# A change to a kernel

A Trainium2 kernel in Tile for eight cores. Each change is traced through the code before it is run; then its result is given, and at the end why.

## The inputs

From the reference program:

~~~python
kernel_name = 'mk_adj_resnorm_d2_adj_r2_e395fe'
~~~

The reference program's inputs, by name, type and shape, before any split over the cores:

~~~text
x: bfloat16 [4096, 128]
adj: bfloat16 [4096, 4096]
L0_gnn_W1: bfloat16 [128, 128]
L0_gnn_f1: bfloat16 [4096]
L0_gnn_W2: bfloat16 [128, 128]
L0_gnn_f2: bfloat16 [4096]
L1_gnn_W1: bfloat16 [128, 128]
L1_gnn_W2: bfloat16 [128, 128]
L1_gnn_Wf: bfloat16 [128, 128]
~~~

## The kernel

This version passes the check below.

~~~python
import concourse.bass as bass
import concourse.tile as tile
from concourse import mybir
from concourse.masks import make_identity
BF = mybir.dt.bfloat16
F32 = mybir.dt.float32
AF = mybir.ActivationFunctionType
ALU = mybir.AluOpType
ET = mybir.EngineType
GROUPS = [list(range(8))]
R = 8
T = 4
P = 128
BANK = 2048
def input_shard_spec():
    sh = ("core_a", "core_b", "hbm")
    return {
        "adj": (sh, None),
        "L0_gnn_f1": (sh,),
        "L0_gnn_f2": (sh,),
    }
def kernel(tc, ins, outs):
    nc = tc.nc
    out = outs[0]
    adj = ins["adj"]
    x = ins["x"]
    with (
        tc.sbuf_pool(name="sb", bufs=1) as sb,
        tc.psum_pool(name="pacc", bufs=1) as pacc,
        tc.psum_pool(name="psm", bufs=1) as psm,
        tc.psum_pool(name="flex", bufs=1) as flex,
    ):
        ident = sb.tile([P, P], BF, name="ident")
        make_identity(nc, ident[:])
        anp = {}
        adj_v = adj[:, :].rearrange("(q t) j -> q t j", t=T)
        xs = [sb.tile([P, 2, T, P], BF, name=f"xs{g}") for g in range(4)]
        xv = x[:, :].rearrange("(r p t) d -> p r t d", r=R, t=T)
        W = {}
        f = {}
        xo = sb.tile([P, T, P], BF, name="xo")
        def load_a(t0, t1, g0, g1):
            a = sb.tile([P, t1 - t0, 1024 * (g1 - g0)], BF, name=f"an{t0}_{g0}")
            nc.sync.dma_start(out=a[:], in_=adj_v[:, t0:t1, 1024 * g0 : 1024 * g1])
            for t in range(t0, t1):
                for g in range(g0, g1):
                    anp[t, g] = a[:, t - t0, 1024 * (g - g0) : 1024 * (g - g0 + 1)]
        def load_x(g):
            nc.sync.dma_start(out=xs[g][:], in_=xv[:, 2 * g : 2 * g + 2])
        def load_w(n):
            W[n] = sb.tile([P, P], BF, name=n)
            nc.sync.dma_start(out=W[n][:], in_=ins[n][:, :])
        def load_f(n):
            f[n] = sb.tile([P, T], BF, name=n)
            nc.sync.dma_start(out=f[n][:], in_=ins[n][:].rearrange("(p t) -> p t", t=T))
        wt = sb.tile([P, 512], BF, name="wt")
        nc.vector.memset(wt[:], 0.0)
        with tc.manual_schedule(engines={ET.SP}):
            for g in range(4):
                load_a(0, 1, g, g + 1)
                load_a(1, 2, g, g + 1)
                load_x(g)
                load_a(2, 3, g, g + 1)
                if g < 2:
                    load_a(3, 4, g, g + 1)
                if g == 2:
                    load_w("L0_gnn_W1")
                    load_f("L0_gnn_f1")
            for g in range(2, 4):
                load_a(3, 4, g, g + 1)
            load_w("L0_gnn_W2")
            load_f("L0_gnn_f2")
            load_w("L1_gnn_W1")
            load_w("L1_gnn_W2")
            load_w("L1_gnn_Wf")
            pid = nc.sync.partition_id()
            nc.sync.dma_start(out=xo[:], in_=x[bass.ds(pid * 512, 512), :].rearrange("(p t) d -> p t d", t=T))
        epst = sb.tile([P, 1], F32, name="epst")
        nc.vector.memset(epst[:], 1e-5)
        mh = sb.tile([P, 2], F32, name="mh")
        nc.vector.memset(mh[:], -0.5)
        AT = sb.tile([P, T, R * T, P], BF, name="AT")
        S = [[sb.tile([P, R, P], BF, name=f"S{k}_{t}") for t in range(T)] for k in range(3)]
        XN = [sb.tile([P, R, P], BF, name=f"XN{t}") for t in range(T)]
        XT = [sb.tile([P, R, P], BF, name=f"XT{t}") for t in range(T)]
        OG = [sb.tile([P, R, 2 * P], BF, name="OG0")] + [sb.tile([p, R, 2 * P], BF, name=f"OG{k}") for k, p in ((1, 64), (2, 32), (3, 32))]
        shared = [s[:] for k in S for s in k] + [s[:] for s in XN + XT + OG]
        def slot(k, shape, name):
            if k < 2:
                return pacc.tile(shape, F32, tag=f"a{k}", name=name)
            return flex.tile(shape, F32, name=name, offset=BANK * (5 - k))
        def acc_tile(c, shape, name):
            return slot((1, 2, 3, 0)[c], shape, name)
        nsm = [0]
        def small(name, shape=(P, P), k=None):
            if k is None:
                k = nsm[0] % 2
                nsm[0] += 1
            return psm.tile(list(shape), F32, tag=f"s{k}", name=name)
        with (
            tc.collective(replica_groups=GROUPS, shared_outs=shared, sems=len(shared)) as cc,
            tc.manual_schedule(engines={ET.PE, ET.Activation, ET.Pool, ET.DVE}),
        ):
            wps = small("wps", [P, 512], 0)
            for _ in range(6):
                nc.tensor.matmul(wps[:], lhsT=wt[:, 0:P], rhs=wt[:], start=True, stop=True)
            nsem = [0]
            def gather(dst, src, pat="R p f -> S p R f"):
                k = nsem[0]
                nsem[0] += 1
                inc = cc.remote_dma_broadcast_einops(dst[:], src, remote_sem=cc.sems[k], repeat=pat,
                                                     sizes={"c": 2} if "c" in pat else None)
                cc.wait_inc(cc.sems[k], inc, acquire=[dst[:]])
            acc1 = {}
            npt = [0]
            def trans(t, g):
                i = npt[0]
                npt[0] += 1
                pt = flex.tile([P, 8, P], BF, name=f"pt{i}", offset=BANK * (i % 3))
                for k in range(8):
                    h, tt = k // 4, k % 4
                    nc.tensor.transpose(pt[:, k, :], anp[t, g][:, 512 * h + tt : 512 * (h + 1) : T], ident[:])
                dst = AT[:, t, 8 * g : 8 * g + 8, :]
                if i % 2 == 0:
                    nc.vector.tensor_copy(dst, pt[:])
                else:
                    nc.scalar.copy(dst, pt[:])
            def m1(t, g):
                if g == 0:
                    acc1[t] = small("acc1_3", k=1) if t == 3 else slot(t, [P, P], f"acc1_{t}")
                for k in range(8):
                    kt = 8 * g + k
                    nc.tensor.matmul(acc1[t][:], lhsT=xs[g][:, k // 4, k % 4, :], rhs=AT[:, t, kt, :],
                                     start=(kt == 0), stop=(kt == 31))
            def fin_a(a, name, relu=False, dve=False):
                b = sb.tile([P, P], BF, name=name + "b")
                if dve:
                    nc.vector.tensor_copy(b[:], a[:])
                elif relu:
                    nc.scalar.activation(b[:], a[:], AF.Relu)
                else:
                    nc.scalar.copy(b[:], a[:])
                return b
            def fin_b(b, w, name, dst, fb=None, k=None, act=False):
                ps = small(name + "p", k=k)[:]
                nc.tensor.matmul(ps, lhsT=b[:], rhs=w, start=True, stop=True)
                s = sb.tile([P, P], BF, name=name + "s")
                if act:
                    nc.scalar.activation(s[:], ps, AF.Copy, scale=fb)
                elif fb is not None:
                    nc.vector.tensor_scalar_mul(s[:], ps, fb)
                else:
                    nc.vector.tensor_copy(s[:], ps)
                gather(dst, s[:])
            def fin1b(b, t):
                fin_b(b, W["L0_gnn_W1"][:], f"f1_{t}", S[0][t], fb=f1f[:, t : t + 1], k=0, act=t == 0)
            def fin2b(b, t):
                fin_b(b, W["L0_gnn_W2"][:], f"f2_{t}", S[1][t])
            def blk(a, src, k, c, natural, start, stop):
                for r in range(R):
                    kt = 4 * r + k
                    st = start and r == 0
                    sp = stop and r == R - 1
                    if natural:
                        nc.tensor.matmul(a[:], lhsT=AT[:, c, kt, :], rhs=src[k][:, r, :], start=st, stop=sp)
                    else:
                        nc.tensor.matmul(a[:], lhsT=src[k][:, r, :], rhs=AT[:, c, kt, :], start=st, stop=sp)
            acc2, acc3, acc4 = {}, {}, {}
            def b2(k, c):
                if k == 0:
                    acc2[c] = acc_tile(c, [P, P], f"acc2_{c}")
                blk(acc2[c], S[0], k, c, False, k == 0, k == 3)
            def b3(k, c):
                if k == 0:
                    acc3[c] = acc_tile(c, [P, P], f"acc3_{c}")
                blk(acc3[c], S[1], k, c, True, k == 0, k == 3)
            def b4(k, c):
                if k == 0:
                    acc4[c] = acc_tile(c, [P, P], f"acc4_{c}")
                    nc.tensor.matmul(acc4[c][:], lhsT=ident[:], rhs=xo[:, c, :], start=True, stop=False)
                blk(acc4[c], S[2], k, c, True, False, k == 3)
            fb = {}
            f1f = sb.tile([P, T], F32, name="f1f")
            units = [(t, g) for g in range(4) for t in range(4 if g < 2 else 3)] + [(3, 2), (3, 3)]
            nu = len(units)
            for i in range(nu + 2):
                if i < nu:
                    trans(*units[i])
                if i == 12:
                    nc.gpsimd.tensor_copy(f1f[:], f["L0_gnn_f1"][:])
                if i >= 2:
                    t, g = units[i - 2]
                    if g == 3 and t in (1, 2):
                        fin1b(fb[t - 1], t - 1)
                    m1(t, g)
                    if g == 3:
                        fb[t] = fin_a(acc1[t], f"f1_{t}", dve=t in (0, 2))
                if i == nu:
                    fin1b(fb[2], 2)
            b2(0, 0)
            fin1b(fb[3], 3)
            b2(1, 0)
            for k, c in [(0, 1), (1, 1), (2, 0), (2, 1), (3, 0)]:
                b2(k, c)
            h = {}
            h[0] = fin_a(acc2[0], "f2_0", relu=True)
            b2(3, 1)
            h[1] = fin_a(acc2[1], "f2_1", relu=True)
            fin2b(h[0], 0)
            b2(0, 2)
            fin2b(h[1], 1)
            for k in range(1, 4):
                b2(k, 2)
            h[2] = fin_a(acc2[2], "f2_2", relu=True)
            b2(0, 3)
            fin2b(h[2], 2)
            for k in range(1, 4):
                b2(k, 3)
            h[3] = fin_a(acc2[3], "f2_3", relu=True)
            def fin3(t):
                s = sb.tile([P, P], BF, name=f"f3_{t}s")
                nc.vector.tensor_tensor(
                    out=s[:], in0=acc3[t][:], in1=f["L0_gnn_f2"][:, t : t + 1].to_broadcast([P, P]), op=ALU.mult)
                gather(S[2][t], s[:])
            b3(0, 0)
            fin2b(h[3], 3)
            for k, c in [(1, 0), (0, 1), (1, 1), (2, 0), (2, 1), (3, 0)]:
                b3(k, c)
            fin3(0)
            b3(3, 1)
            fin3(1)
            for k in range(4):
                b3(k, 2)
            fin3(2)
            for k in range(4):
                b3(k, 3)
            fin3(3)
            G = sb.tile([P, P], BF, name="G")
            pg = small("pg")[:]
            nc.tensor.matmul(pg, lhsT=W["L1_gnn_W1"][:], rhs=W["L1_gnn_W2"][:], start=True, stop=True)
            nc.vector.tensor_copy(G[:], pg)
            WfT = sb.tile([P, P], BF, name="WfT")
            pw = small("pw")[:]
            nc.tensor.matmul(pw, lhsT=W["L1_gnn_Wf"][:], rhs=ident[:], start=True, stop=True)
            wst = sb.tile([P, 6], F32, name="wst")
            wmv = sb.tile([P, 2], F32, name="wmv")
            nc.vector.bn_stats(wst[:], pw)
            nc.vector.bn_aggr(wmv[:], wst[:])
            nc.vector.tensor_scalar_sub(WfT[:], pw, wmv[:, 0:1])
            WfI = sb.tile([P, P], BF, name="WfI")
            identc = sb.tile([P, P], F32, name="identc")
            nc.vector.tensor_scalar_add(identc[:], ident[:], -1.0 / P)
            wfc = sb.tile([P, P], F32, name="wfc")
            nc.vector.tensor_scalar_sub(wfc[:], pw, wmv[:, 0:1])
            nc.vector.tensor_tensor(out=WfI[:], in0=wfc[:], in1=identc[:], op=ALU.add)
            dummy = sb.tile([P, 1], F32, name="dummy")
            nc.scalar.activation(dummy[:], epst[:], AF.Tanh)
            def ln_stats(y, name, act):
                st = sb.tile([P, 6], F32, name=name + "st")
                mv = sb.tile([P, 2], F32, name=name + "mv")
                ve = sb.tile([P, 1], F32, name=name + "ve")
                rs = sb.tile([P, 1], F32, name=name + "rs")
                nc.vector.bn_stats(st[:], y)
                nc.vector.bn_aggr(mv[:], st[:])
                if act:
                    nc.scalar.activation(ve[:], mv[:, 1:2], AF.Sqrt, bias=epst[:])
                    nc.vector.reciprocal(rs[:], ve[:])
                else:
                    nc.vector.tensor_scalar_add(ve[:], mv[:, 1:2], 1e-5)
                    nc.gpsimd.tensor_tensor(out=rs[:], in0=ve[:], in1=mh[:, 0:1], op=ALU.pow)
                return mv, rs
            x1 = sb.tile([P, T, P], BF, name="x1")
            x1T = [sb.tile([P, P], BF, name=f"x1T{t}") for t in range(T)]
            qT = [sb.tile([P, 2, P], BF, name=f"qT{k}") for k in range(2)]
            x1Tq = sb.tile([P, 2, P], BF, name="x1Tq")
            lns = {}
            def fin4s(t):
                lns[t] = ln_stats(acc4[t][:], f"ln1_{t}", False)
            def fin4n(t):
                mv, rs = lns[t]
                nc.vector.tensor_scalar(x1[:, t, :], acc4[t][:], mv[:, 0:1], rs[:], op0=ALU.subtract, op1=ALU.mult)
            def copy(t, dst, src):
                if t >= 2:
                    nc.vector.tensor_copy(dst, src)
                else:
                    nc.scalar.copy(dst, src)
            def fin4x(t):
                pxt = small(f"pxt{t}")[:]
                nc.tensor.matmul(pxt, lhsT=x1[:, t, :], rhs=ident[:], start=True, stop=True)
                copy(t, x1T[t][:], pxt)
                gather(XT[t], x1T[t][:])
            def fin4q(t):
                pq = small(f"pq{t}")[:]
                nc.tensor.matmul(pq, lhsT=G[:], rhs=x1T[t][:], start=True, stop=True)
                nc.vector.tensor_copy(qT[t // 2][:, t % 2, :], pq)
            def fin4w(t):
                px = small(f"px{t}")[:]
                nc.tensor.matmul(px, lhsT=x1T[t][:], rhs=WfT[:], start=True, stop=True)
                xw = sb.tile([P, P], BF, name=f"xw{t}")
                copy(t, xw[:], px)
                gather(XN[t], xw[:])
            nz = [0]
            work = []
            blocks = [(0, 2, 0, 128), (2, 2, 0, 64), (2, 2, 64, 64)]
            for b in range(3):
                nk = 4 if b == 0 else 8
                gs = [(k, r0, nk) for k in range(T) for r0 in range(0, R, nk)]
                if b == 2:
                    gs[-1:] = [(3, 0, 4), (3, 4, 4)]
                for i, (k, r0, n) in enumerate(gs):
                    work.append((b, k, r0, n, i == 0, i == len(gs) - 1))
            zs = {}
            pps = {}
            accs = {}
            ov = out[:, :].rearrange("(r p t) d -> p r t d", r=R, t=T)
            def zgroup(i):
                b, k, r0, nk, first, last = work[i]
                c0, nch, q0, nq = blocks[b]
                if b == 2 and nk == 4:
                    z = small(f"z{i}", [P, nk, nch, nq])
                else:
                    z = flex.tile([P, nk, nch, nq], F32, name=f"z{i}", offset=2 * BANK * (i % 2))
                rhs = qT[c0 // 2][:, :, q0 : q0 + nq]
                if b == 2:
                    rhs = rhs.rearrange("p c (h q) -> p h c q", h=2)
                for n in range(nk):
                    dst = z[:, n, :, :]
                    if b == 2:
                        dst = dst.rearrange("p c q -> p (c q)").rearrange("p (h c q) -> p h c q", h=2, c=2)
                    nc.tensor.matmul(dst, lhsT=XT[k][:, r0 + n, :], rhs=rhs, start=True, stop=True)
                th = sb.tile([P, nk, nch, nq], BF, tag=f"th{i % 4}", name=f"th_{i}")
                nc.scalar.activation(th[:], z[:], AF.Tanh, scale=-0.5)
                zs[i] = th
            def mask(i):
                b, k, r0, nk, first, last = work[i]
                c0, nch, q0, nq = blocks[b]
                pp = sb.tile([P, nk, nch, nq], BF, tag=f"pp{i % 5}", name=f"pp_{i}")
                kt0 = 4 * r0 + k
                at = AT[:, c0 : c0 + nch, kt0 : kt0 + 4 * (nk - 1) + 1 : 4, q0 : q0 + nq]
                if b < 2:
                    o, z = (v[:].rearrange("p n c q -> p c n q") for v in (pp, zs[i]))
                else:
                    at = at.rearrange("p c n (h q) -> p n h c q", h=2)
                    o, z = (v[:].rearrange("p n c q -> p n (c q)").rearrange("p n (h c q) -> p n h c q", h=2, c=2)
                            for v in (pp, zs[i]))
                nc.vector.tensor_tensor(out=o, in0=z, in1=at, op=ALU.mult)
                pps[i] = pp
            def parts(b):
                return (0, 1) if b == 0 else (0,)
            def acc_start(b):
                a = accs[b] = pacc.tile([P, len(parts(b)), P], F32, tag=f"a{1 - b % 2}", name=f"acc5_{b}")
                if b == 0:
                    nc.tensor.matmul(a[:], lhsT=wt[:, 0:P], rhs=wt[:, 0 : 2 * P], start=True, stop=False)
                for c in parts(b):
                    lhs = x1T[c][:] if b == 0 else x1Tq[:, b - 1, :]
                    nc.tensor.matmul(a[:, c, :], lhsT=lhs, rhs=WfI[:], start=b > 0, stop=False)
            def acc_step(i):
                b, k, r0, nk, first, last = work[i]
                if first:
                    acc_start(b)
                for n in range(nk):
                    for c in parts(b):
                        pp = pps[i][:, n, c, :] if b == 0 else pps[i][:, n, :, :].rearrange("p c q -> p (c q)")
                        nc.tensor.matmul(accs[b][:, c, :], lhsT=pp, rhs=XN[k][:, r0 + n, :],
                                         start=False, stop=last and n == nk - 1 and c == parts(b)[-1])
                if last:
                    return b
            def fin5_stats(b):
                n = len(parts(b))
                st = sb.tile([P, n, 6], F32, name=f"ln2st{b}")
                mv = sb.tile([P, n, 2], F32, name=f"ln2mv{b}")
                ve = sb.tile([P, n], F32, name=f"ln2ve{b}")
                rs = sb.tile([P, n], F32, name=f"ln2rs{b}")
                for c in parts(b):
                    nc.vector.bn_stats(st[:, c, :], accs[b][:, c, :])
                for c in parts(b):
                    nc.vector.bn_aggr(mv[:, c, :], st[:, c, :])
                nc.vector.tensor_scalar_add(ve[:], mv[:, :, 1], 1e-5)
                nc.gpsimd.tensor_tensor(out=rs[:], in0=ve[:], in1=mh[:, 0:n], op=ALU.pow)
                ob = sb.tile([P, n * P], BF, name=f"ob{b}")
                for _ in range((2, 3)[b]):
                    yield
                for c in parts(b):
                    nc.vector.tensor_scalar(ob[:, c * P : (c + 1) * P], accs[b][:, c, :], mv[:, c, 0:1], rs[:, c : c + 1],
                                            op0=ALU.subtract, op1=ALU.mult)
                fin5_out(b, ob)
            def fin5_last(b):
                y = accs[b][:, 0, :]
                sq = sb.tile([P, P], BF, name="sq")
                ss = small("ss")[:, 0:1]
                sd = sb.tile([P, 1], F32, name="sd")
                rs = sb.tile([P, 1], F32, name="rs5")
                ob = sb.tile([P, P], BF, name=f"ob{b}")
                nc.scalar.activation(sq[:], y, AF.Square, accum_out=ss)
                nc.scalar.activation(sd[:], ss, AF.Sqrt, scale=1.0 / P, bias=epst[:])
                store(1)
                nc.vector.reciprocal(rs[:], sd[:])
                nc.vector.tensor_tensor(out=ob[:], in0=y, in1=rs[:].to_broadcast([P, P]), op=ALU.mult)
                fin5_out(b, ob)
            def fin5_out(b, ob):
                if b == 0:
                    gather(OG[0], ob[:])
                    store(0)
                elif b == 1:
                    gather(OG[1], ob[:], pat="R (c q) d -> S q R (c d)")
                else:
                    for h in range(2):
                        gather(OG[2 + h], ob[64 * h : 64 * h + 64, :], pat="R (c q) d -> S q R (c d)")
                    store(2)
                    store(3)
            def store(k):
                c0, q0, nq = ((0, 0, 128), (2, 0, 64), (2, 64, 32), (2, 96, 32))[k]
                eng = nc.scalar if k in (1, 3) else nc.sync
                eng.dma_start(out=ov[q0 : q0 + nq, :, c0 : c0 + 2, :],
                              in_=OG[k][:].rearrange("p r (c d) -> p r c d", c=2))
            for k, c in [(0, 0), (1, 0), (2, 0), (0, 1), (3, 0)]:
                b4(k, c)
            fin4s(0)
            b4(1, 1)
            b4(2, 1)
            fin4n(0)
            b4(3, 1)
            fin4s(1)
            b4(0, 2)
            fin4x(0)
            b4(1, 2)
            fin4q(0)
            fin4w(0)
            b4(2, 2)
            fin4n(1)
            b4(3, 2)
            fin4x(1)
            fin4s(2)
            b4(0, 3)
            fin4q(1)
            fin4w(1)
            b4(1, 3)
            zgroup(0)
            fin4n(2)
            b4(2, 3)
            fin4x(2)
            zgroup(1)
            mask(0)
            b4(3, 3)
            fin4q(2)
            fin4w(2)
            fin4s(3)
            mask(1)
            fin4n(3)
            LAG = 2
            n = len(work)
            fins = []
            for i in range(2, n + LAG):
                if i < n - 2:
                    zgroup(i)
                if i == n - 3:
                    zgroup(n - 2)
                    zgroup(n - 1)
                if i < n and i != 3:
                    mask(i)
                for gen in list(fins):
                    if next(gen, 0) == 0:
                        fins.remove(gen)
                if i == n - 1:
                    nc.scalar.activation(dummy[:], epst[:], AF.Sqrt)
                b = acc_step(i - LAG)
                if i == 3:
                    fin4x(3)
                    mask(3)
                if i == 4:
                    fin4q(3)
                    fin4w(3)
                    for bb in range(2):
                        for c in range(2):
                            dst = x1Tq[:, bb, 64 * c : 64 * c + 64] if bb == 0 else x1Tq[:, bb, :].rearrange(
                                "p (h c q) -> p c h q", h=2, c=2)[:, c]
                            src = x1T[2 + c][:, 64 * bb : 64 * bb + 64]
                            nc.gpsimd.tensor_copy(dst, src if bb == 0 else src.rearrange("p (h q) -> p h q", h=2))
                if b is not None and b < 2:
                    fins.append(fin5_stats(b))
                    next(fins[-1])
            fin5_last(2)
~~~

## The check

Each version is built for the chip and then run in the instruction-level simulator with its race detector on. The run must end, and the outputs must be finite and agree with the reference within bounds. A version can fail by a data race, a semaphore race, a deadlock, NaN or inf, wrong values, a read of memory that it has not written, or a refusal by the build. The simulator fills memory that was never written with NaN and refuses most reads of bytes that still belong to an earlier tile. Tile gives a tile its slot at its first write; tiles of one tag take their slots in the order in which the code first writes them, while other ready work may be reordered; a deadlock over slots is found when the kernel is built.

## Change 1, to the kernel above

~~~diff
--- before.py
+++ after.py
@@ -83,7 +83,7 @@
         S = [[sb.tile([P, R, P], BF, name=f"S{k}_{t}") for t in range(T)] for k in range(3)]
         XN = [sb.tile([P, R, P], BF, name=f"XN{t}") for t in range(T)]
         XT = [sb.tile([P, R, P], BF, name=f"XT{t}") for t in range(T)]
-        OG = [sb.tile([P, R, 2 * P], BF, name="OG0")] + [sb.tile([p, R, 2 * P], BF, name=f"OG{k}") for k, p in ((1, 64), (2, 32), (3, 32))]
+        OG = [sb.tile([p, R, 2 * P], BF, name=f"OG{k}") for k, p in enumerate((64, 64, 64, 32, 32))]
         shared = [s[:] for k in S for s in k] + [s[:] for s in XN + XT + OG]
         def slot(k, shape, name):
             if k < 2:
@@ -272,7 +272,7 @@
             x1 = sb.tile([P, T, P], BF, name="x1")
             x1T = [sb.tile([P, P], BF, name=f"x1T{t}") for t in range(T)]
             qT = [sb.tile([P, 2, P], BF, name=f"qT{k}") for k in range(2)]
-            x1Tq = sb.tile([P, 2, P], BF, name="x1Tq")
+            x1Tq = [sb.tile([P, P], BF, name=f"x1Tq{b}") for b in range(4)]
             lns = {}
             def fin4s(t):
                 lns[t] = ln_stats(acc4[t][:], f"ln1_{t}", False)
@@ -301,91 +301,72 @@
                 gather(XN[t], xw[:])
             nz = [0]
             work = []
-            blocks = [(0, 2, 0, 128), (2, 2, 0, 64), (2, 2, 64, 64)]
-            for b in range(3):
-                nk = 4 if b == 0 else 8
-                gs = [(k, r0, nk) for k in range(T) for r0 in range(0, R, nk)]
-                if b == 2:
-                    gs[-1:] = [(3, 0, 4), (3, 4, 4)]
-                for i, (k, r0, n) in enumerate(gs):
-                    work.append((b, k, r0, n, i == 0, i == len(gs) - 1))
+            order = [(b, k, 0, 8) for k in range(T) for b in range(2)] + [(2, k, 0, 8) for k in range(T)]
+            order += [(3, k, 0, 8) for k in range(3)] + [(3, 3, 0, 4), (3, 3, 4, 4)]
+            for b, k, r0, nk in order:
+                work.append((b, k, r0, nk, k == 0, k == 3 and r0 + nk == R))
+            def flat(b, ap):
+                if b < 3:
+                    return ap.rearrange("p n (c q) -> p c n q", c=2)
+                return ap.rearrange("p n (h c q) -> p n h c q", h=2, c=2)
             zs = {}
             pps = {}
             accs = {}
             ov = out[:, :].rearrange("(r p t) d -> p r t d", r=R, t=T)
             def zgroup(i):
                 b, k, r0, nk, first, last = work[i]
-                c0, nch, q0, nq = blocks[b]
-                if b == 2 and nk == 4:
-                    z = small(f"z{i}", [P, nk, nch, nq])
-                else:
-                    z = flex.tile([P, nk, nch, nq], F32, name=f"z{i}", offset=2 * BANK * (i % 2))
-                rhs = qT[c0 // 2][:, :, q0 : q0 + nq]
-                if b == 2:
+                if nk == 4:
+                    z = small(f"z{i}", [P, nk, P])
+                else:
+                    z = flex.tile([P, nk, P], F32, name=f"z{i}", offset=2 * BANK * (i % 2))
+                q0 = 64 * (b % 2)
+                rhs = qT[b // 2][:, :, q0 : q0 + 64]
+                if b == 3:
                     rhs = rhs.rearrange("p c (h q) -> p h c q", h=2)
                 for n in range(nk):
-                    dst = z[:, n, :, :]
-                    if b == 2:
-                        dst = dst.rearrange("p c q -> p (c q)").rearrange("p (h c q) -> p h c q", h=2, c=2)
+                    dst = z[:, n, :]
+                    dst = dst.rearrange("p (h c q) -> p h c q", h=2, c=2) if b == 3 else dst.rearrange("p (c q) -> p c q", c=2)
                     nc.tensor.matmul(dst, lhsT=XT[k][:, r0 + n, :], rhs=rhs, start=True, stop=True)
-                th = sb.tile([P, nk, nch, nq], BF, tag=f"th{i % 4}", name=f"th_{i}")
+                th = sb.tile([P, nk, P], BF, tag=f"th{i % 4}", name=f"th_{i}")
                 nc.scalar.activation(th[:], z[:], AF.Tanh, scale=-0.5)
                 zs[i] = th
             def mask(i):
                 b, k, r0, nk, first, last = work[i]
-                c0, nch, q0, nq = blocks[b]
-                pp = sb.tile([P, nk, nch, nq], BF, tag=f"pp{i % 5}", name=f"pp_{i}")
+                pp = sb.tile([P, nk, P], BF, tag=f"pp{i % 5}", name=f"pp_{i}")
                 kt0 = 4 * r0 + k
-                at = AT[:, c0 : c0 + nch, kt0 : kt0 + 4 * (nk - 1) + 1 : 4, q0 : q0 + nq]
-                if b < 2:
-                    o, z = (v[:].rearrange("p n c q -> p c n q") for v in (pp, zs[i]))
-                else:
+                c0, q0 = 2 * (b // 2), 64 * (b % 2)
+                at = AT[:, c0 : c0 + 2, kt0 : kt0 + 4 * (nk - 1) + 1 : 4, q0 : q0 + 64]
+                if b == 3:
                     at = at.rearrange("p c n (h q) -> p n h c q", h=2)
-                    o, z = (v[:].rearrange("p n c q -> p n (c q)").rearrange("p n (h c q) -> p n h c q", h=2, c=2)
-                            for v in (pp, zs[i]))
-                nc.vector.tensor_tensor(out=o, in0=z, in1=at, op=ALU.mult)
+                nc.vector.tensor_tensor(out=flat(b, pp[:]), in0=flat(b, zs[i][:]), in1=at, op=ALU.mult)
                 pps[i] = pp
-            def parts(b):
-                return (0, 1) if b == 0 else (0,)
-            def acc_start(b):
-                a = accs[b] = pacc.tile([P, len(parts(b)), P], F32, tag=f"a{1 - b % 2}", name=f"acc5_{b}")
-                if b == 0:
-                    nc.tensor.matmul(a[:], lhsT=wt[:, 0:P], rhs=wt[:, 0 : 2 * P], start=True, stop=False)
-                for c in parts(b):
-                    lhs = x1T[c][:] if b == 0 else x1Tq[:, b - 1, :]
-                    nc.tensor.matmul(a[:, c, :], lhsT=lhs, rhs=WfI[:], start=b > 0, stop=False)
+            def residual(b):
+                for c in range(2):
+                    src = x1T[2 * (b // 2) + c][:, 64 * (b % 2) : 64 * (b % 2) + 64]
+                    dst = x1Tq[b][:, 64 * c : 64 * c + 64]
+                    if b == 3:
+                        src = src.rearrange("p (h q) -> p h q", h=2)
+                        dst = x1Tq[b][:].rearrange("p (h c q) -> p c h q", h=2, c=2)[:, c]
+                    nc.gpsimd.tensor_copy(dst, src)
             def acc_step(i):
                 b, k, r0, nk, first, last = work[i]
                 if first:
-                    acc_start(b)
+                    accs[b] = pacc.tile([P, P], F32, tag=f"a{1 - b % 2}", name=f"acc5_{b}")
+                    nc.tensor.matmul(accs[b][:], lhsT=x1Tq[b][:], rhs=WfI[:], start=True, stop=False)
                 for n in range(nk):
-                    for c in parts(b):
-                        pp = pps[i][:, n, c, :] if b == 0 else pps[i][:, n, :, :].rearrange("p c q -> p (c q)")
-                        nc.tensor.matmul(accs[b][:, c, :], lhsT=pp, rhs=XN[k][:, r0 + n, :],
-                                         start=False, stop=last and n == nk - 1 and c == parts(b)[-1])
+                    nc.tensor.matmul(accs[b][:], lhsT=pps[i][:, n, :], rhs=XN[k][:, r0 + n, :],
+                                     start=False, stop=last and n == nk - 1)
                 if last:
                     return b
-            def fin5_stats(b):
-                n = len(parts(b))
-                st = sb.tile([P, n, 6], F32, name=f"ln2st{b}")
-                mv = sb.tile([P, n, 2], F32, name=f"ln2mv{b}")
-                ve = sb.tile([P, n], F32, name=f"ln2ve{b}")
-                rs = sb.tile([P, n], F32, name=f"ln2rs{b}")
-                for c in parts(b):
-                    nc.vector.bn_stats(st[:, c, :], accs[b][:, c, :])
-                for c in parts(b):
-                    nc.vector.bn_aggr(mv[:, c, :], st[:, c, :])
-                nc.vector.tensor_scalar_add(ve[:], mv[:, :, 1], 1e-5)
-                nc.gpsimd.tensor_tensor(out=rs[:], in0=ve[:], in1=mh[:, 0:n], op=ALU.pow)
-                ob = sb.tile([P, n * P], BF, name=f"ob{b}")
-                for _ in range((2, 3)[b]):
+            def fin5(b):
+                mv, rs = ln_stats(accs[b][:], f"ln2_{b}", False)
+                for _ in range(3 if b == 2 else 2):
                     yield
-                for c in parts(b):
-                    nc.vector.tensor_scalar(ob[:, c * P : (c + 1) * P], accs[b][:, c, :], mv[:, c, 0:1], rs[:, c : c + 1],
-                                            op0=ALU.subtract, op1=ALU.mult)
+                ob = sb.tile([P, P], BF, name=f"ob{b}")
+                nc.vector.tensor_scalar(ob[:], accs[b][:], mv[:, 0:1], rs[:], op0=ALU.subtract, op1=ALU.mult)
                 fin5_out(b, ob)
             def fin5_last(b):
-                y = accs[b][:, 0, :]
+                y = accs[b][:]
                 sq = sb.tile([P, P], BF, name="sq")
                 ss = small("ss")[:, 0:1]
                 sd = sb.tile([P, 1], F32, name="sd")
@@ -393,24 +374,21 @@
                 ob = sb.tile([P, P], BF, name=f"ob{b}")
                 nc.scalar.activation(sq[:], y, AF.Square, accum_out=ss)
                 nc.scalar.activation(sd[:], ss, AF.Sqrt, scale=1.0 / P, bias=epst[:])
-                store(1)
                 nc.vector.reciprocal(rs[:], sd[:])
                 nc.vector.tensor_tensor(out=ob[:], in0=y, in1=rs[:].to_broadcast([P, P]), op=ALU.mult)
                 fin5_out(b, ob)
             def fin5_out(b, ob):
-                if b == 0:
-                    gather(OG[0], ob[:])
-                    store(0)
-                elif b == 1:
-                    gather(OG[1], ob[:], pat="R (c q) d -> S q R (c d)")
+                if b < 3:
+                    gather(OG[b], ob[:], pat="R (c q) d -> S q R (c d)")
+                    store(b)
                 else:
                     for h in range(2):
-                        gather(OG[2 + h], ob[64 * h : 64 * h + 64, :], pat="R (c q) d -> S q R (c d)")
-                    store(2)
+                        gather(OG[3 + h], ob[64 * h : 64 * h + 64, :], pat="R (c q) d -> S q R (c d)")
                     store(3)
+                    store(4)
             def store(k):
-                c0, q0, nq = ((0, 0, 128), (2, 0, 64), (2, 64, 32), (2, 96, 32))[k]
-                eng = nc.scalar if k in (1, 3) else nc.sync
+                c0, q0, nq = ((0, 0, 64), (0, 64, 64), (2, 0, 64), (2, 64, 32), (2, 96, 32))[k]
+                eng = nc.scalar if k == 4 else nc.sync
                 eng.dma_start(out=ov[q0 : q0 + nq, :, c0 : c0 + 2, :],
                               in_=OG[k][:].rearrange("p r (c d) -> p r c d", c=2))
             for k, c in [(0, 0), (1, 0), (2, 0), (0, 1), (3, 0)]:
@@ -434,6 +412,8 @@
             b4(0, 3)
             fin4q(1)
             fin4w(1)
+            residual(0)
+            residual(1)
             b4(1, 3)
             zgroup(0)
             fin4n(2)
@@ -470,13 +450,9 @@
                 if i == 4:
                     fin4q(3)
                     fin4w(3)
-                    for bb in range(2):
-                        for c in range(2):
-                            dst = x1Tq[:, bb, 64 * c : 64 * c + 64] if bb == 0 else x1Tq[:, bb, :].rearrange(
-                                "p (h c q) -> p c h q", h=2, c=2)[:, c]
-                            src = x1T[2 + c][:, 64 * bb : 64 * bb + 64]
-                            nc.gpsimd.tensor_copy(dst, src if bb == 0 else src.rearrange("p (h q) -> p h q", h=2))
-                if b is not None and b < 2:
-                    fins.append(fin5_stats(b))
+                    for bb in range(2, 4):
+                        residual(bb)
+                if b is not None and b < 3:
+                    fins.append(fin5(b))
                     next(fins[-1])
-            fin5_last(2)
+            fin5_last(3)
~~~

### Trace

1. The hunks in order.
 - `OG`: four tiles (128, 64, 32, 32 partitions) become five (64, 64, 64, 32, 32); `shared` and `sems=len(shared)` follow.
 - `x1Tq`: one [P,2,P] tile becomes four [P,P] tiles.
 - `work`: built from `order`; blocks 0..3 of 64 local rows by two chunks, with blocks 0 and 1 interleaved over k.
 - `zgroup`, `mask`, `flat`: z, th and pp become [P,nk,P], in the same flex offsets and the same th/pp tags.
 - `acc_step`: one [P,P] accumulator per block, tag `a{1 - b % 2}`; the zero matmul goes.
 - `fin5`, `fin5_last`, `fin5_out`, `store`: per-block LayerNorm, five gathers, five stores; `store(1)` leaves `fin5_last`.
 - Call sites: `residual(0)`, `residual(1)` after `fin4w(1)`; `residual(2)`, `residual(3)` at i == 4; `fin5` for b < 3.

2. Semaphore count. `shared` holds 12 S, 4 XN, 4 XT and 5 OG: 25. Gathers: fin1b 4, fin2b 4, fin3 4, fin4x 4, fin4w 4, then three from blocks 0..2 and two from block 3: 25. The last index used is 24, inside `cc.sems`. No index is used twice, since `nsem[0] += 1` follows each read.

3. The work list. `order` gives (0,0),(1,0),(0,1),(1,1),(0,2),(1,2),(0,3),(1,3) as items 0..7, then b=2 as 8..11, b=3 with k 0..2 as 12..14, and two half groups at 15 and 16. So n = 17, as before (8+4+5). `first` is k == 0: items 0, 1, 8, 12, one per block. `last` needs k == 3 and r0 + nk == 8: items 6, 7, 11, 16; item 15 ends at 4 and is not last. Each block receives all 4 × 8 source tiles.

4. z shapes. For nk = 8, z is 8·128·4 = 4096 B, two banks at offset 0 or 4096, the old size. For nk = 4 it is 2048 B, one psm bank. `z[:, n, :]` covers 512 B and stays inside one bank. For b < 3 dst is [P,2,64] and rhs `qT[b // 2][:, :, q0 : q0 + 64]` is [P,2,64]. For b = 3 both are [P,2,2,32] as h,c,q.

5. Mask shapes. For b < 3, `at` is [P,2,8,64] and `flat` gives "p c n q", also [P,2,8,64]. For b = 3, `at` is p n h c q and `flat` gives the same, with nk 8 or 4. Column m of pp is therefore c·64+q for blocks 0..2, and h·64+c·32+q for block 3, in th, pp and z alike.

6. Does the residual agree with that column order? For b < 3, `dst = x1Tq[b][:, 64 * c : 64 * c + 64]` takes 64 columns of x1T[2·(b//2)+c] at 64·(b%2). For b = 3, `(h c q) -> p c h q` sliced at c gives [P,2,32], matching the source [P,2,32]. Both c passes fill all 128 columns. These are SBUF-to-SBUF copies on GpSimd, which has no PSUM access but needs none here.

7. Are the residual's inputs written first? `residual(0)` and `residual(1)` read x1T[0] and x1T[1], written by `fin4x(0)` and `fin4x(1)` above them. Blocks 2 and 3 read x1T[2] (before the loop) and x1T[3] (`fin4x(3)` at i = 3) at i = 4. The first readers are acc_step(0) at i = 2, acc_step(1) at i = 3, acc_step(8) at i = 10 and acc_step(12) at i = 14. Every write precedes its read in the code, so Tile tracks the dependence.

8. Are the gathered operands ready? qT[0] is complete after `fin4q(1)`, before `zgroup(0)`. XT[3] is gathered at i = 3 and first read by zgroup(6). XN[2] is sent before the loop and read by acc_step(4) at i = 6; XN[3] is sent at i = 4 and read by acc_step(6) at i = 8. qT[1] is finished at i = 4 and first needed by zgroup(8). No use precedes its producer.

9. Accumulator slots. acc5_0 takes a1, last held by acc4[0], whose final reader is `fin4n(0)`. acc5_1 now opens at i = 3 rather than after block 0, and takes a0, held by acc4[3]. Can that lock? `fin4n(3)` is emitted on DVE before the loop and needs only `b4(3, 3)` and its statistics, all earlier in code. `fin4x(3)` follows acc_step(1) on PE but produces nothing acc_step(1) needs. It closes at `fin4n(3)`.

10. Two groups open at once. Blocks 0 and 1 accumulate alternately with `start=True` on each one's first matmul. The Trainium skill's PSUM page says `first_mm` clears written-bits over the output's bank and quadrants; a0 and a1 are separate tiles in separate banks, so neither clears the other. The removed zero matmul served two slices in one bank, which no longer exist.

11. Reuse of a1 by acc5_2 is the tightest spot. acc_step(6) at i = 8 returns 0; `next` emits the statistics and stops at yield one. At i = 9 it stops at yield two. At i = 10 the `fins` loop runs before `b = acc_step(i - LAG)`, so the final `tensor_scalar` reading acc5_0 is emitted before acc_step(8) opens acc5_2. That DVE read waits for mask(10) ahead of it, whose z is earlier on PE: no cycle.

12. The other generators. fin5(1) starts at i = 9 and ends at i = 11; a0 is reopened at i = 14. fin5(2) starts at i = 13, with three yields through i = 15, and ends at i = 16, before the loop's last trip at i = 18. `next(gen, 0)` returns None at a yield, and None == 0 is false, so no generator is dropped early; `list(fins)` makes removal safe.

13. th and pp rotation. th15 (tag 3) follows th_11 and th16 (tag 0) follows th_12; masks 11 and 12 precede i = 14. pp_i returns after five masks and is consumed two trips later. Both sizes remain 2048 B per full group.

14. Outputs. The gather pattern with c = 2 maps 128 rows to 64 partitions for OG[0..2], and 64 rows to 32 for OG[3], OG[4]. Store regions are chunks 0–1 rows 0–63 and 64–127, then chunks 2–3 rows 0–63, 64–95 and 96–127: disjoint and complete. Each store follows its gather's `acquire=[dst[:]]`. Moving `store(1)` drops no wait. The body of `wait_inc` is not shown; five distinct semaphores and destinations are what the printed lines give.

15. Space. OG adds 4096 B and x1Tq 512 B per partition. Large terms: an 32768, AT 32768, S 24576, XN+XT 16384, OG 20480, th+pp 18432, xs 8192, the rest about 17 KB, near 171 KB in all against roughly 208 KiB. PSUM stays at 2+2+4 banks.

16. Names. `blocks`, `parts`, `acc_start` and `fin5_stats` have no remaining user; `ln2_{b}` gives distinct tile names.

17. Nothing found survives. The riskiest new access is acc5_2's first write into a1 at i = 10, closed by the `fins` loop standing above `b = acc_step(i - LAG)`. The forecast is a pass.

Verdict before the run: it passes the check (chance of passing: 91 in 100).

### Result

The version passed the check.

## Why change 1 passed

A near version read memory that it had not written, or went out of bounds:

~~~text
concourse.bass_interp.WorkerFailure: Worker process crashed during simulation: 1 (exit code 1), 2 (exit code 1), 3 (exit code 1), 4 (exit code 1), 5 (exit code 1), 6 (exit code 1), 7 (exit code 1), 8 (exit code 1)
Worker 1 raised RuntimeError: Attempt to read data for sbuf tensor XT3_198 (id: 58) accessed memory that's uninitialized
(The other workers' errors are in this exception's `raised`, and on stderr.)
~~~

From that version to this one:

~~~diff
--- before.py
+++ after.py
@@ -302,10 +302,8 @@
             nz = [0]
             work = []
-            for b in range(4):
-                gs = [(k, 0, 8) for k in range(T)]
-                if b == 3:
-                    gs[-1:] = [(3, 0, 4), (3, 4, 4)]
-                for i, (k, r0, n) in enumerate(gs):
-                    work.append((b, k, r0, n, i == 0, i == len(gs) - 1))
+            order = [(b, k, 0, 8) for k in range(T) for b in range(2)] + [(2, k, 0, 8) for k in range(T)]
+            order += [(3, k, 0, 8) for k in range(3)] + [(3, 3, 0, 4), (3, 3, 4, 4)]
+            for b, k, r0, nk in order:
+                work.append((b, k, r0, nk, k == 0, k == 3 and r0 + nk == R))
             def flat(b, ap):
                 if b < 3:
@@ -416,4 +414,5 @@
             fin4w(1)
             residual(0)
+            residual(1)
             b4(1, 3)
             zgroup(0)
@@ -452,5 +451,5 @@
                     fin4q(3)
                     fin4w(3)
-                    for bb in range(1, 4):
+                    for bb in range(2, 4):
                         residual(bb)
                 if b is not None and b < 3:
~~~

The place where the near version broke is the first use of `XT[3]`. It is filled by `gather(XT[t], x1T[t][:])` inside `fin4x(3)`. The loop calls that at `if i == 3:`, after that trip's `zgroup(i)` and `acc_step`.

Any work item with k = 3 must therefore have an index above 3. The line `order = [(b, k, 0, 8) for k in range(T) for b in range(2)]` interleaves blocks 0 and 1. Items 0 to 5 have k = 0, 0, 1, 1, 2, 2, and the first k = 3 item is number 6, read by `zgroup(6)` at i = 6, three trips after the gather was issued. `acquire=[dst[:]]` then makes that later read wait for the count.

The near version built the list block by block with `gs = [(k, 0, 8) for k in range(T)]`, so item 3 was (0, 3). `zgroup(3)` at i = 3 read `XT[3][:, r0 + n, :]` before the gather stood in the code, and no wait could cover it. The message names exactly that: `XT3_198` read while uninitialized.

The rule has two halves: the declared wait covers this core's later reads and writes of the acquired buffer, not earlier ones, and the check refuses a matmul's read, like this one, of memory that was never written, as the message shows. The kernel before the change was protected by groups of four in block 0, which also put the first k = 3 at item 6.

The trace in hindsight. Step 8 decided it: "XT[3] is gathered at i = 3 and first read by zgroup(6)", resting on the item list in step 3. Both recount correctly, as do the 25 semaphores, the 17 items, the generator trips and the space total.

Step 17 put the greatest risk at acc5_2's reuse of a1, whereas the near run broke at the first use of `XT[3]`; step 8 had already closed that.

Step 14 left open the body of `wait_inc`, which is not printed. That the declared wait covers later accesses of `acquire=`, not earlier ones, is a settled fact. The pass is consistent with five ordered output gathers and with the slot reuse in steps 9 and 11. On a chip this is not run.

To carry over. When a loop's work list is reordered or its groups enlarged, find the first item that uses each gathered tile and compare its trip with the trip, and the place within it, where the gather is issued.
